# A change to a kernel

A Trainium2 kernel in raw Bass. Each change is traced through the code before it is run; then its result is given, and at the end why.

## The inputs

From the reference program:

~~~python
kernel_name = 'mk_seq_preln_d1_jaxref_r4_332231'
_drawn_inputs = setup_inputs
def setup_inputs(seed: int=0):
    np.random.seed(seed)
    _w = jnp.asarray
    def _L0_attn_setup():
        import jax, jax.numpy as jnp
        import numpy as np
        B, S, QD = (2, 1024, 512)
        H, D = (32, 64)
        INNER = H * D
        key = jax.random.key(seed)
        ks = jax.random.split(key, 6)
        scale = 1.0 / np.sqrt(QD)
        return {'hidden_states': jax.random.normal(ks[0], (B, S, QD), dtype=jnp.float32), 'Wq': jax.random.normal(ks[1], (QD, INNER), dtype=jnp.float32) * scale, 'Wk': jax.random.normal(ks[2], (QD, INNER), dtype=jnp.float32) * scale, 'Wv': jax.random.normal(ks[3], (QD, INNER), dtype=jnp.float32) * scale, 'Wo': jax.random.normal(ks[4], (INNER, QD), dtype=jnp.float32) * (1.0 / np.sqrt(INNER)), 'bo': jax.random.normal(ks[5], (QD,), dtype=jnp.float32) * 0.01}
    _L0_attn_in = _L0_attn_setup()
    def _L0_ffn_setup():
        import jax, jax.numpy as jnp
        import numpy as np
        E, TOP_K, D, H = (8, 2, 512, 352)
        B, S = (2, 512)
        key = jax.random.key(seed)
        ks = jax.random.split(key, 8)
        x = jax.random.normal(ks[0], (B, S, D), dtype=jnp.float32)
        gate_w = jax.random.normal(ks[1], (E, D), dtype=jnp.float32) * (1.0 / np.sqrt(D))
        gate_b = jax.random.normal(ks[2], (E,), dtype=jnp.float32) * 0.01
        bias = jnp.zeros((E,), dtype=jnp.float32)
        w1 = jax.random.normal(ks[3], (E, H, D), dtype=jnp.float32) * (1.0 / np.sqrt(D))
        b1 = jax.random.normal(ks[4], (E, H), dtype=jnp.float32) * 0.01
        w2 = jax.random.normal(ks[5], (E, D, H), dtype=jnp.float32) * (1.0 / np.sqrt(H))
        b2 = jax.random.normal(ks[6], (E, D), dtype=jnp.float32) * 0.01
        return {'x': x, 'gate_w': gate_w, 'gate_b': gate_b, 'bias': bias, 'w1': w1, 'b1': b1, 'w2': w2, 'b2': b2}
    _L0_ffn_in = _L0_ffn_setup()
    _d = {'L0_attn_hidden_states': _L0_attn_in['hidden_states'], 'L0_attn_Wq': _L0_attn_in['Wq'], 'L0_attn_Wk': _L0_attn_in['Wk'], 'L0_attn_Wv': _L0_attn_in['Wv'], 'L0_attn_Wo': _L0_attn_in['Wo'], 'L0_attn_bo': _L0_attn_in['bo'], 'L0_ffn_gate_w': _L0_ffn_in['gate_w'], 'L0_ffn_gate_b': _L0_ffn_in['gate_b'], 'L0_ffn_bias': _L0_ffn_in['bias'], 'L0_ffn_w1': _L0_ffn_in['w1'], 'L0_ffn_b1': _L0_ffn_in['b1'], 'L0_ffn_w2': _L0_ffn_in['w2'], 'L0_ffn_b2': _L0_ffn_in['b2']}
    _x0 = _d['L0_attn_hidden_states']
    _d['L0_attn_hidden_states'] = jax.random.normal(jax.random.fold_in(jax.random.key(seed), 1), (1, 2048, 512), dtype=_x0.dtype)
    del _x0
    return _d
def setup_inputs(seed=0):
    import zlib
    import numpy as np
    out = dict(_drawn_inputs(seed))
    spreads = {'L0_ffn_bias': (0.0, 0.1)}
    factors = {'L0_ffn_b1': 8.0, 'L0_ffn_b2': 8.0}
    for name, (base, spread) in spreads.items():
        noise = np.random.default_rng([zlib.crc32(name.encode()), seed]).standard_normal(out[name].shape)
        drawn = base * np.exp(spread * noise) if base else spread * noise
        out[name] = jnp.asarray(drawn.astype(out[name].dtype))
    for name, factor in factors.items():
        out[name] = (out[name] * factor).astype(out[name].dtype)
    return out
~~~

## The kernel

This version passes the check below. Parts that the changes do not touch are left out, as marked.

~~~python
from contextlib import ExitStack
import concourse.bass as bass
from concourse import mybir
F32 = mybir.dt.float32
F32R = mybir.dt.float32r
BF16 = mybir.dt.bfloat16
F16 = mybir.dt.float16
I32 = mybir.dt.int32
U32 = mybir.dt.uint32
ALU = mybir.AluOpType
ACT = mybir.ActivationFunctionType
AX_X = mybir.AxisListType.X
ds = bass.ds
P = 128
T = 2048
# ... lines 16 to 18 left out
NT = T // P
FB = D // P
CW = 512
# ... lines 22 to 25 left out
E = 8
H = 352
EH = E * H
HB = 3
HR = H - 2 * P
W1T = EH // P
NS = T * 2 // P + E - 1
TW = NS + 1
# ... lines 34 to 37 left out
KB = 1024
BASE = 16512
def block_kernel(nc, x, Wq, Wk, Wv, Wo, bo, gate_w, gate_b, gbias, w1, b1, w2, b2, out):
# ... lines 41 to 98 left out
    topi8 = sb("topi8", E, M0 + 5184, U32)
# ... lines 100 to 108 left out
    eps = sb("eps", 1, M0 + 5824)
    warm = sb("warm", 1, M0 + 5632)
# ... lines 111 to 114 left out
    top = sb("top", NT * E, M0 + 6048)
# ... lines 116 to 118 left out
    tile_expert = sb("tile_expert", TW, M0 + 7392, I32)
    b1T = sb("b1T", HB * E, M0 + 7552)
# ... lines 121 to 124 left out
    w2_hi = sb("w2_hi", E * HB * D, 88 * KB, F32R)
    w2_lo = sb("w2_lo", E * HB * D, 136 * KB, F32R)
    w1_at = [(n * KB) for n in (152, 154, 156, 158, 190, 192, *range(104, 122, 2), 134, 136, 194, 182, 184, 186, 188)]
# ... lines 128 to 134 stand in the diff
    R2 = 196 * KB
    used = [R2]
    def small_sb(name, cols, dt=F32):
        at_ = used[0]
        used[0] += -(-(2 if dt is BF16 else 4) * cols // 32) * 32
        assert used[0] <= R2 + 4 * KB
        return sb(name, cols, at_, dt)
    iota_e = small_sb("iota_e", E)
# ... lines 143 to 145 left out
    iota_p = small_sb("iota_p", 1)
    ebase = small_sb("ebase", E)
    idp = small_sb("idp", NT)
    before = small_sb("before", P, BF16)
    ones_b = small_sb("ones_b", P, BF16)
    cum = [small_sb(f"cum{b}", E, BF16) for b in range(2)]
    mask = [small_sb(f"mask{b}", E, BF16) for b in range(2)]
    hot = [small_sb(f"hot{b}", 2 * E) for b in range(2)]
# ... lines 154 to 159 stand in the diff
    cmp = small_sb("cmp", TW * E)
    small = small_sb("small", 6 * E)
    meta_row = small_sb("meta_row", 1, I32)
    AT_END = 195 * KB + 384
    padt = sb("padt", TW, AT_END)
    add_base = sb("add_base", NS, AT_END + 160)
    same = sb("same", NS, AT_END + 320)
# ... lines 167 to 173 left out
    gate_e = sb("gate_e", TW, M0 + 7840)
# ... lines 175 to 184 left out
    with ExitStack() as ctx:
        def pb(name, n=1):
            return ctx.enter_context(nc.psum_tensor(name, [P, n * 512], F32))
        def sem(name):
            return ctx.enter_context(nc.semaphore(name))
        pA = pb("pA", 4)
        pK = pb("pK", 2)
# ... lines 192 to 265 left out
        dots_done = sem("dots_done")
# ... lines 267 to 274 left out
        topi_done = sem("topi_done")
        top_kept = sem("top_kept")
# ... lines 277 to 281 left out
        w_put = sem("w_put")
        w_hi_ready = sem("w_hi_ready")
        w_lo_ready = sem("w_lo_ready")
        neg_ready = sem("neg_ready")
        w_sub_put = sem("w_sub_put")
        w_act_ready = sem("w_act_ready")
        meta_filled = sem("meta_filled")
        s_meta = [sem(f"s_meta{i}") for i in range(2)]
        s_metain = sem("s_metain")
        meta_src_ready = sem("meta_src_ready")
        route_step = sem("route_step")
        mask_ready = sem("mask_ready")
# ... lines 294 to 299 stand in the diff
        experts_ready = sem("experts_ready")
        after_ready = sem("after_ready")
# ... lines 302 to 304 left out
        gate_step = sem("gate_step")
        exp_ready = sem("exp_ready")
# ... lines 307 to 311 left out
        s_add = [sem(f"s_add{i}") for i in range(2)]
# ... lines 313 to 320 left out
        hT_lo_ready = sem("hT_lo_ready")
        y_put = sem("y_put")
# ... lines 323 to 330 stand in the diff
            if k < W1T:
                return bank.rearrange("p (f n) -> p f n", f=FB), P, \
                    w1_to[:, :].rearrange("p (f n) -> p f n", f=FB)[:, :, k * P:(k + 1) * P]
            e, hb = divmod(k - W1T, HB)
            w = min(P, W2C - hb * P)
            at_ = (e * HB + hb) * D
            return bank[0:w], w, w2_to[0:w, at_:at_ + D]
        WK_SPLIT = ((2, 1), (3, 1), (4, 1), (5, 1), (8, 2), (9, 2), (10, 2), (11, 2), (13, 3), (14, 3), (15, 3), (15, 3))
# ... lines 339 to 345 stand in the diff
        by8 = lambda a: a.rearrange("p (n e) -> p n e", e=E)
        tiles_of, up_to, spare, past = (small[:, i * E:(i + 1) * E] for i in range(4))
        blocks = lambda a: a[:, :].rearrange("p (f n) -> p f n", f=FB)
        gw_bank = (pA[:, 0:512], pA[:, 512:1024], gw_late[:, 2 * D:3 * D])
        m_bank = lambda n: pA[:, 0:512] if isinstance(n, int) and n >= NP - 4 else pX[:, :]
        halves = lambda a: a[:, :].rearrange("p (a n) -> p a n", a=2)
        y_bank = lambda i: pA[:, (i - (NS - 2)) * 512:(i - (NS - 3)) * 512] if isinstance(i, int) and i >= NS - 2 else pK[:, 512:1024]
        @block.sync
        def _(sp):
# ... lines 355 to 376 left out
            def load_pair(n, b):
                sp.dma_start(wv_in[:, b * D:(b + 1) * D].rearrange("p (f n) -> p f n", f=FB),
                             Wv[:, ds(n * P, P)].rearrange("(f p) n -> p f n", p=P)).then_inc(s_wv[b], 16)
                sp.dma_start(wo_in[:, b * D:(b + 1) * D], Wo[ds(n * P, P), :]).then_inc(s_wv[b], 16)
# ... lines 381 to 423 left out
            def next_xnT(t):
                sp.wait_ge(xnT_hi_ready, t + (NC * NT + 2))
                sp.wait_ge(xnT_lo_ready, t + (NC * NT + 2))
                if not isinstance(t, int) or t + 2 < NT:
                    sp.dma_start(xnT_in[:, :], xnT_dram[ds(t + 2, 1)].rearrange("a p n -> (a p) n")).then_inc(s_xnTin, 16)
# ... lines 429 to 434 left out
            def tile_io(t):
# ... lines 436 to 438 left out
                sp.dma_start(out[ds((t - 1) * P, P), :], x2[:, :]).then_inc(x2_stored, 16)
                sp.wait_ge(xb_ready, t + 1)
                sp.dma_start(x_in[:, :], x[ds((t + 1) * P, P), :]).then_inc(s_xin, 16)
                sp.wait_ge(xn2_ready, t)
                sp.dma_start(xn2_dram[ds((t - 1) * P, P), :], xn2[:, :]).then_inc(xn2_stored, 16)
# ... lines 444 to 469 left out
            sp.wait_ge(dots_done, E * (NT - 2))
# ... lines 471 to 479 left out
            sp.wait_ge(w_sub_put, 4)
            load_w2(3)
# ... lines 482 to 490 stand in the diff
            sp.wait_ge(s_add[0], 16 * (NS // 2 + 1))
            sp.wait_ge(s_add[1], 16 * (NS // 2))
            sp.wait_ge(x2_stored, 16 * NT)
            sp.wait_ge(dump_stored, 32)
        @block.gpsimd
        def _(pool):
            pool.memset(ident[:, :], 1.0).then_inc(pool_own, 1)
            pool.wait_ge(pool_own, 1)
            pool.affine_select(ident[:, :], ident[:, :], pattern=[[-1, P]], base=0, channel_multiplier=1,
                               compare_op=ALU.is_equal, fill=0.0).then_inc(ident_ready, 1)
            pool.memset(eps[:, :], EPS).then_inc(consts_ready, 1)
# ... lines 502 to 505 left out
            def link(ins):
                linked[0] += 1
                ins.then_inc(pool_link, 1)
                pool.wait_ge(pool_link, linked[0])
            def keep_xn(t, b):
                pool.wait_ge(xn_ready, t + 1)
                pool.tensor_copy(xn[:, ds(t * D, D)], xn_new[:, b * D:(b + 1) * D]).then_inc(xn_kept, 1)
# ... lines 513 to 520 left out
            def pool_operands(n):
                b = slice(n % 2 * D, (n % 2 + 1) * D)
                pool.wait_ge(operands_hi, n + 1)
                pool.tensor_tensor(wv_lo[:, b], wv_in[:, b], f(wv_hi[:, b]), ALU.subtract).then_inc(wv_lo_ready, 1)
                pool.tensor_tensor(wo_lo[:, b], wo_in[:, b], f(wo_hi[:, b]), ALU.subtract).then_inc(wo_lo_ready, 1)
# ... lines 526 to 535 left out
            def put_xb(t):
# ... lines 537 to 539 left out
                pool.tensor_tensor(xb[:, :], x_in[:, :], bo_b[:, :], ALU.add).then_inc(xb_ready, 1)
# ... lines 541 to 568 left out
            def step(r, i, ins):
                ins.then_inc(route_step, 1)
                pool.wait_ge(route_step, STEPS * r + i)
                pool.nop(nofuse=True)
            def put_mask(r, b, stored):
                pool.wait_ge(top_kept, r + 1)
                pool.nop(nofuse=True)
                step(r, 1, pool.tensor_copy(idx2[b][:, :], topi[:, ds(r * E, 2)]))
# ... lines 577 to 589 stand in the diff
                pool.wait_ge(slot_ready, r + 1)
                step(r, 4, pool.tensor_tensor(pair2(prod), pair2(hot[b]), over2(slot8[b]), ALU.mult))
                step(r, 5, pool.tensor_tensor(pair2(prod)[:, :, 0:4], pair2(prod)[:, :, 0:4], pair2(prod)[:, :, 4:8], ALU.add))
# ... lines 593 to 598 stand in the diff
            put_xb(1)
            put_xb(2)
            put_mask(0, 0, None)
            put_slots(0, 0)
            put_xb(3)
            put_mask(1, 1, None)
            put_slots(1, 1)
            with pool.Fori(2, NT // 2) as h:
# ... lines 607 to 612 left out
            def gather(i):
                if i == 0:
                    pool.wait_ge(ids_ready, 1)
                if i >= 2:
                    pool.wait_ge(gT_put, i - 1)
                pool.indirect_dma_start(xg[:, i % 2 * D:(i % 2 + 1) * D], None, xn2_dram,
                                        bass.IndirectOffsetOnAxis(slot_token[:, i:i + 1].bitcast(U32), 0)).then_inc(s_g[i % 2], 16)
            def add_out(i):
                if i >= 3:
                    other = pool.value_load(add_after[0:1, i - 1:i], min_val=16, max_val=16 * NS)
                if i == NS - 1:
                    last = pool.value_load(add_last[0:1, 0:1], min_val=16, max_val=16 * NS)
                    pool.wait_ge(s_add[i % 2], last)
                    pool.nop(nofuse=True)
                elif i >= 2:
                    pool.wait_ge(s_add[i % 2], 16 * (i // 2))
                if i >= 3:
                    pool.wait_ge(s_add[1 - i % 2], other)
                    pool.nop(nofuse=True)
                elif i >= 1:
                    pool.wait_ge(s_add[1 - i % 2], 16)
                pool.wait_ge(y_ready, i + 1)
                rows = y_last[:, :] if i == NS - 1 else y[:, i % 2 * D:(i % 2 + 1) * D]
                pool.indirect_dma_start(out, bass.IndirectOffsetOnAxis(slot_token[:, i:i + 1].bitcast(U32), 0),
                                        rows, None, bounds_check=T - 1, oob_is_err=False,
                                        compute_op=ALU.add).then_inc(s_add[i % 2], 16)
            def put_b2(e):
                pool.tensor_copy(w2_in[e][:, :].rearrange("p (f n) -> p f n", f=FB)[:, :, H:H + 1],
                                 b2T[:, e * FB:(e + 1) * FB].unsqueeze(2)).then_inc(b2_put, 1)
# ... lines 642 to 649 stand in the diff
                ins.then_inc(table_step, 1)
                pool.wait_ge(table_step, tabled[0])
            def fold(a, n):
                while n > 1:
                    n //= 2
                    tab(pool.tensor_tensor(a[:, :, 0:n], a[:, :, 0:n], a[:, :, n:2 * n], ALU.add))
# ... lines 656 to 660 left out
            pool.wait_ge(dots_done, E * (NT - 2))
# ... lines 662 to 668 left out
            tab(pool.tensor_tensor(row8, past.unsqueeze(1), spare.unsqueeze(1), ALU.mult))
            fold(row8, E)
            tab(pool.tensor_tensor(row8[:, :, 0:1], row8[:, :, 0:1], iota_p[:, :].unsqueeze(1), ALU.add))
            tab(pool.tensor_scalar(meta_row[:, :].unsqueeze(1), row8[:, :, 0:1], float(MROWS - 1), None, ALU.min))
            for b in range(2):
                pool.wait_ge(s_meta[b], 16 * NT)
            pool.indirect_dma_start(meta_in[:, :], None, meta_rows, bass.IndirectOffsetOnAxis(meta_row[:, :].bitcast(U32), 0)
                                    ).then_inc(s_metain, 16)
# ... lines 677 to 696 stand in the diff
            tab(pool.tensor_copy(add_base[:, :], add_iota[:, 0:NS]))
            tab(pool.tensor_tensor(same[:, :], padt[:, 1:TW], padt[:, 0:NS], ALU.subtract))
            tab(pool.tensor_scalar(same[:, :], same[:, :], 0.0, None, ALU.is_equal))
            tab(pool.tensor_tensor(same2[:, 0:1], padt[:, NS - 1:NS], padt[:, NS - 3:NS - 2], ALU.subtract))
            tab(pool.tensor_scalar(padt[:, 0:NS], padt[:, 0:NS], E - 0.5, None, ALU.is_ge))
            tab(pool.tensor_tensor(same[:, 0:NS - 1], same[:, 0:NS - 1], padt[:, 1:NS], ALU.add))
            tab(pool.tensor_scalar(same[:, :], same[:, :], 1.0, -16.0, ALU.min, ALU.mult))
            tab(pool.tensor_scalar(same2[:, 1:2], same2[:, 0:1], 0.0, None, ALU.is_equal))
            tab(pool.tensor_tensor(same[:, :], same[:, :], add_base[:, :], ALU.add))
            tab(pool.tensor_tensor(same2[:, 0:1], same2[:, 1:2], padt[:, NS - 1:NS], ALU.add))
            tab(pool.tensor_scalar(same2[:, 1:2], same2[:, 0:1], 1.0, -16.0, ALU.min, ALU.mult))
            tab(pool.tensor_scalar(add_last[:, :], same2[:, 1:2], float(16 * (NS // 2)), None, ALU.add))
            pool.tensor_copy(add_after[:, :], same[:, :]).then_inc(after_ready, 1)
            pool.wait_ge(after_ready, 1)
            for i in range(3, 5):
                gather(i)
            for i in range(NS):
# ... lines 714 to 719 stand in the diff
                if c == 0:
                    act.wait_ge(s_wk0[b], 16)
# ... lines 722 to 725 left out
            def sqrt_var(t):
                act.wait_ge(var_ready, t + 1)
                nc.scalar.activation(rs[:, 0:1], mv[:, 1:2], ACT.Sqrt, bias=eps[:, :]).then_inc(sqrt_ready, 1)
            def put_xnT(t):
                act.wait_ge(xnT_put, t + 1)
                nc.scalar.copy(xnT[:, ds(t * D, D)], pT[:, :]).then_inc(xnT_ready, 1)
            def split_xnT(n, t, b):
# ... lines 733 to 737 left out
                nc.scalar.copy(xnT_hi[:, b * D:(b + 1) * D], xnT[:, ds(t * D, D)]).then_inc(xnT_hi_ready, 1)
            def split_xn(n, t, b):
                if not (isinstance(n, int) and n < 2):
                    act.wait_ge(a_done, n - 1)
                nc.scalar.copy(xn_hi[:, b * D:(b + 1) * D], xn[:, ds(t * D, D)]).then_inc(xn_hi_ready, 1)
# ... lines 743 to 793 left out
            def act_pair(n, j):
                nc.scalar.copy(blocks(at_hl)[:, :, 0:P], blocks(at)[:, :, j * P:(j + 1) * P])
                nc.scalar.copy(ks_hl[:, 0:P], kacc[:, ds(n * P, P)]).then_inc(c_hi_ready, 1)
# ... lines 797 to 808 left out
            def act_m(n):
                act.wait_ge(m_put, n + 1)
                nc.scalar.copy(m_hi[:, ds(n * D, D)], m_bank(n)).then_inc(m_hi_ready, 1)
# ... lines 812 to 851 left out
            def act_q(m, b):
# ... lines 853 to 855 left out
                nc.scalar.activation(q[:, b * CW:(b + 1) * CW], pK[:, b * 512:(b + 1) * 512], ACT.Relu).then_inc(q_ready, 1)
# ... lines 857 to 862 left out
            def act_qsT(m, b):
# ... lines 864 to 866 left out
                nc.scalar.copy(qsT_hi[:, b * CW:(b + 1) * CW], pA[:, (2 + b) * 512:(3 + b) * 512]).then_inc(qsT_hi_ready, 1)
# ... lines 868 to 926 left out
            def put_xn2T(t):
                act.wait_ge(xn2T_put, t + 1)
                act.wait_ge(meta_filled, 32)
                nc.scalar.copy(xn2T[:, :], pT[:, :]).then_inc(xn2T_ready, 1)
# ... lines 931 to 976 left out
            def w_hi(k):
                act.wait_ge(w_put, k + 1)
                src, rows, dst = w_step(k, w1_hi, w2_hi, w_bank(k))
                nc.scalar.copy(dst, src).then_inc(w_hi_ready, 1)
            def w_act_lo(k):
                act.wait_ge(w_sub_put, PE_STEPS.index(k) + 1)
# ... lines 983 to 1003 stand in the diff
                    act.wait_ge(h_put, i)
                nc.scalar.copy(gT_hi[:, :], pT[:, :]).then_inc(gT_hi_ready, 1)
            def act_h(i):
# ... lines 1007 to 1009 left out
                nc.scalar.copy(h_in[:, :], pK[:, 0:H]).then_inc(h_ready, 1)
            def act_silu(i, e):
# ... lines 1012 to 1014 left out
                for b in range(HB):
                    w = min(P, H - b * P)
                    last = nc.scalar.activation(hT[0:w, b * P:(b + 1) * P], pX[0:w, b * P:(b + 1) * P], ACT.Silu,
                                                bias=b1T[0:w, ds(b * E + e, 1)])
                last.then_inc(hT_ready, 1)
            def act_tile_e(i, e=None, last=False):
                act_h(i)
                if not last:
                    act_gT(i + 1)
# ... lines 1024 to 1041 stand in the diff
        def _(dve):
            def newton_rstd(n):
                dve.wait_ge(sqrt_ready, n + 1)
                nc.vector.reciprocal(rs[:, 1:2], rs[:, 0:1]).then_inc(rstd_step, 1)
                dve.wait_ge(rstd_step, 4 * n + 1)
                nc.vector.tensor_scalar(rs[:, 2:3], mv[:, 1:2], EPS, rs[:, 1:2], ALU.add, ALU.mult).then_inc(rstd_step, 1)
                dve.wait_ge(rstd_step, 4 * n + 2)
                nc.vector.tensor_scalar(rs[:, 3:4], rs[:, 2:3], rs[:, 1:2], -0.5, ALU.mult, ALU.mult).then_inc(rstd_step, 1)
                dve.wait_ge(rstd_step, 4 * n + 3)
                nc.vector.tensor_scalar(rs[:, 4:5], rs[:, 3:4], 1.5, rs[:, 1:2], ALU.add, ALU.mult).then_inc(rstd_step, 1)
# ... lines 1052 to 1059 left out
            def layernorm1(t, b):
# ... lines 1061 to 1065 left out
                normalize(xn_new[:, b * D:(b + 1) * D], xn[:, ds(t * D, D)]).then_inc(xn_ready, 1)
# ... lines 1067 to 1072 left out
            def split_xnT(n, t, b):
                dve.wait_ge(xnT_hi_ready, n + 1)
                s = slice(b * D, (b + 1) * D)
                lo(xnT_lo[:, s], xnT[:, ds(t * D, D)], xnT_hi[:, s]).then_inc(xnT_lo_ready, 1)
            def split_xn(n, t, b):
                dve.wait_ge(xn_hi_ready, n + 1)
                s = slice(b * D, (b + 1) * D)
                lo(xn_lo[:, s], xn[:, ds(t * D, D)], xn_hi[:, s]).then_inc(xn_lo_ready, 1)
# ... lines 1081 to 1086 left out
            def add_k(c, n, b):
# ... lines 1088 to 1092 left out
                nc.vector.scalar_tensor_tensor(out=acc, in0=pK[:, b * 512:(b + 1) * 512], scalar=0.0, in1=acc,
                                               op0=ALU.max, op1=ALU.add).then_inc(kacc_done, 1)
# ... lines 1095 to 1127 left out
            def dve_pair(n, j, b):
# ... lines 1129 to 1135 left out
                lo(ks_hl[:, P:2 * P], kacc[:, ds(n * P, P)], ks_hl[:, 0:P]).then_inc(c_lo_ready, 1)
            def dve_kvT(n):
# ... lines 1138 to 1141 left out
                nc.vector.tensor_tensor(kvT[:, :], pT[:, 0:P], part[:, 0:P], ALU.add).then_inc(kv_ready, 1)
# ... lines 1143 to 1151 left out
            def dve_m(n):
                dve.wait_ge(m_hi_ready, n + 1)
                lo(m_lo[:, ds(n * D, D)], m_bank(n), m_hi[:, ds(n * D, D)]).then_inc(m_lo_ready, 1)
# ... lines 1155 to 1181 left out
            def dve_q(m, c, b):
# ... lines 1183 to 1185 left out
                nc.vector.tensor_tensor(qs[:, b * CW:(b + 1) * CW], q[:, b * CW:(b + 1) * CW], ksum[:, c * CW:(c + 1) * CW],
                                        ALU.mult).then_inc(qk_ready, 1)
                dve.wait_ge(qk_ready, m + 1)
                nc.vector.tensor_reduce(nrm[:, 0:HC], heads(qs[:, b * CW:(b + 1) * CW]), AX_X, ALU.add).then_inc(nsum_ready, 1)
# ... lines 1190 to 1193 left out
            def dve_qsT(m, b):
                dve.wait_ge(qsT_hi_ready, m + 1)
                s = slice(b * CW, (b + 1) * CW)
                lo(qsT_lo[:, s], pA[:, (2 + b) * 512:(3 + b) * 512], qsT_hi[:, s]).then_inc(qsT_lo_ready, 1)
# ... lines 1198 to 1201 left out
            def residual(t):
# ... lines 1203 to 1207 left out
                nc.vector.tensor_tensor(x2[:, :], o, xb[:, :], ALU.add).then_inc(x2_ready, 1)
# ... lines 1209 to 1214 left out
            def dots(t, first, last):
                dve.wait_ge(xn2_ready, t + 1)
                for e in range(first, last):
# ... lines 1218 to 1221 left out
                    else:
                        dve.wait_ge(dots_done, E * t + (e - 1 - E))
                    nc.vector.scalar_tensor_tensor(out=gprod[e % 2][:, :], in0=xn2[:, :], scalar=1.0, in1=w, op0=ALU.mult,
                                                   op1=ALU.mult, accum_out=scores[:, e:e + 1]).then_inc(dots_done, 1)
            def put_scores(t):
# ... lines 1227 to 1229 left out
                else:
                    dve.wait_ge(dots_done, E * t)
                    s = dots_of = scores[:, :]
                nc.vector.tensor_tensor(s, dots_of, gb_b[:, :], ALU.add).then_inc(score_sum, 1)
                dve.wait_ge(score_sum, t + 1)
                nc.vector.tensor_tensor(s, s, gb2_b[:, :], ALU.add).then_inc(score_ready, 1)
# ... lines 1236 to 1240 left out
                nc.vector.max_index(topi8[:, :], top8[:, :], s).then_inc(topi_done, 1)
                nc.vector.tensor_copy(top[:, ds(t * E, E)], top8[:, :])
                dve.wait_ge(topi_done, t + 1)
                nc.vector.tensor_copy(topi[:, ds(t * E, E)], topi8[:, :]).then_inc(top_kept, 1)
# ... lines 1245 to 1283 left out
            nc.vector.tensor_scalar(neg_ident[:, :], ident[:, :], -1.0, None, ALU.mult).then_inc(neg_ready, 1)
            def put_slot8(r, b):
                dve.wait_ge(rank_put, r + 1)
                dve.wait_ge(r_consts, 1)
                nc.vector.tensor_tensor(slot8[b][:, :], pT[:, 0:E], ebase[:, :], ALU.add).then_inc(slot_ready, 1)
# ... lines 1289 to 1326 left out
            def dve_tile(t, b):
                for c in range(NC):
# ... lines 1329 to 1341 left out
                    if c == 3:
                        put_slot8(t - 2, b)
                        dots(t - 1, 0, 4)
            with dve.Fori(2, NT // 2 - 1) as h:
# ... lines 1346 to 1348 left out
            dve_tile(NT - 1, 1)
            dve_qsT(4 * NT - 1, 1)
# ... lines 1351 to 1364 stand in the diff
                c8 = by8(cmp[:, 0:E * E])
                v.tensor_copy(n_e[:, :], pT[:, E:2 * E]).then_inc(tiles_step, 1)
# ... lines 1367 to 1369 left out
                v.tensor_reduce(tiles_of, c16, AX_X, ALU.add).then_inc(tiles_step, 1)
                dve.wait_ge(tiles_step, 3)
# ... lines 1372 to 1390 stand in the diff
            def put_gates():
                dve.wait_ge(exp_ready, 1)
                v.tensor_scalar(far[:, :], gate_e[:, :], 1.0, None, ALU.add).then_inc(gate_sum, 1)
                dve.wait_ge(gate_sum, 1)
                v.reciprocal(slot_gate[:, :], far[:, :]).then_inc(gate_rec, 1)
                v.tensor_tensor(gate_e[:, :], gate_e[:, :], gate_s[:, :], ALU.max).then_inc(gate_rec, 1)
                dve.wait_ge(gate_rec, 2)
                v.tensor_tensor(slot_gate[:, :], gate_e[:, :], slot_gate[:, :], ALU.mult).then_inc(gates_ready, 1)
            def dve_gT(i):
                dve.wait_ge(gT_hi_ready, i + 1)
                lo(gT_lo[:, :], pT[:, :], gT_hi[:, :]).then_inc(gT_lo_ready, 1)
            def dve_hT(i, b):
                dve.wait_ge(hT_ready, i + 1)
                if not (isinstance(i, int) and i < 2):
                    dve.wait_ge(y_put, i - 1)
                v.tensor_copy(hT_hi[b][:, :], hT[:, :]).then_inc(hT_hi_ready, 1)
                dve.wait_ge(hT_hi_ready, i + 1)
                lo(hT_lo[b][:, :], hT[:, :], hT_hi[b][:, :]).then_inc(hT_lo_ready, 1)
            def dve_y(i, b, added):
                dve.wait_ge(y_put, i + 1)
                if not (isinstance(i, int) and i < 2):
# ... lines 1412 to 1426 stand in the diff
                dve_gT(i + 1)
                dve_y(i - 2, i % 2, 0)
                dve_hT(i, i % 2)
            with dve.Fori(2, NS // 2) as h:
                for b in range(2):
                    dve_gT(2 * h + (b + 1))
# ... lines 1433 to 1437 left out
            dve.wait_ge(gT_put, NS - 1)
            dve.wait_ge(y_put, NS)
            v.tensor_scalar(y_last[:, :], y_bank(NS - 1), slot_gate[:, NS - 1:NS], None, ALU.mult).then_inc(y_ready, 1)
        @block.tensor
        def _(pe):
# ... lines 1443 to 1450 left out
            def transpose_xn(t, b):
# ... lines 1452 to 1454 left out
                for i in range(FB):
                    last = nc.tensor.transpose(pT[:, i * P:(i + 1) * P], xn_new[:, b * D + i * P:b * D + (i + 1) * P], ident[:, :])
                last.then_inc(xnT_put, 1)
            def project_k(n, c, b):
# ... lines 1459 to 1461 left out
                for i in range(FB):
                    if isinstance(n, int) and n == 0:
                        pe.wait_ge(wk_lo_ready, i + 1)
                    last = three(pK[:, b * 512:(b + 1) * 512], two((xnT_hi, xnT_lo), b * D + i * P, P),
                                 two((wk_hi, wk_lo), c * (FB * CW) + i * CW, CW), i == 0, i == FB - 1)
                last.then_inc(kproj_done, 1)
            def accumulate_at(n, b, start=False, stop=False):
                pe.wait_ge(xn_lo_ready, n + 1)
                pe.wait_ge(k_lo_ready, n + 1)
                for i in range(FB):
                    last = three(pA[:, i * 512:(i + 1) * 512], two((xn_hi, xn_lo), b * D + i * P, P),
                                 two((k_hi, k_lo), b * CW, CW), start, stop)
                last.then_inc(a_done, 1)
# ... lines 1475 to 1542 left out
            def project_q(m, t, c, b):
# ... lines 1544 to 1552 left out
                for i in range(FB):
                    last = three(pK[:, bank * 512:(bank + 1) * 512], two((xnT_hi, xnT_lo), b * D + i * P, P),
                                 two((wq_hi[c], wq_lo[c]), i * CW, CW), i == 0, i == FB - 1)
                last.then_inc(q_put, 1)
# ... lines 1557 to 1564 left out
            def times_m(m, c, b, o):
# ... lines 1566 to 1568 left out
                for j in range(CB):
                    last = three(o, two((qsT_hi, qsT_lo), b * CW + j * P, P),
                                 two((m_hi, m_lo), (c * CB + j) * D, D), c == 0 and j == 0, c == NC - 1 and j == CB - 1)
                last.then_inc(o_put, 1)
# ... lines 1573 to 1582 left out
            def transpose_xn2(t):
                pe.wait_ge(xn2_ready, t + 1)
                for i in range(FB):
                    last = nc.tensor.transpose(pT[:, i * P:(i + 1) * P], xn2[:, i * P:(i + 1) * P], ident[:, :])
                last.then_inc(xn2T_put, 1)
            def score(n):
                pe.wait_ge(xn2T_ready, n + 1)
                for i in range(FB):
                    last = nc.tensor.matmul(pT[:, 0:E], xn2T[:, i * P:(i + 1) * P], gwT[:, i * E:(i + 1) * E],
                                            start=i == 0, stop=i == FB - 1)
                last.then_inc(score_put, 1)
# ... lines 1594 to 1634 left out
            project_q(11, 2, 3, 0)
            transpose_qs(10, 0)
            times_m(9, 1, 1, pX[:, :])
# ... lines 1638 to 1644 stand in the diff
                nc.tensor.matmul(pT[:, 0:E], before[:, :], mask[b][:, :], start=True, stop=False)
                i = nc.tensor.matmul(pT[:, 0:E], ones_b[:, :], cum[b][:, :], start=False, stop=True)
                if isinstance(r, int) and r == NT - 1:
                    nc.tensor.matmul(pT[:, E:2 * E], ones_b[:, :], mask[b][:, :], start=True, stop=False)
                    i = nc.tensor.matmul(pT[:, E:2 * E], ones_b[:, :], cum[b][:, :], start=False, stop=True)
                i.then_inc(rank_put, 1)
# ... lines 1651 to 1685 left out
            def w_transpose(k):
                if k == 0:
                    pe.wait_ge(s_w1a, 16 * 6)
                    pe.wait_ge(q_ready, NC * NT)
                if k == 2:
                    pe.wait_ge(dots_done, E * (NT - 2))
                if k == 6:
# ... lines 1693 to 1702 stand in the diff
                    pe.wait_ge(b2_put, e + 1)
                raw(k, True).then_inc(w_put, 1)
            def subtract_hi(k):
                pe.wait_ge(w_hi_ready, k + 1)
                raw(k, False)
                dst, rows, hi = w_step(k, w1_hi, w2_hi, w_bank(k))
                nc.tensor.matmul(dst, neg_ident[0:rows, 0:rows], hi, start=False, stop=True).then_inc(w_sub_put, 1)
            w_transpose(0)
            w_transpose(1)
            transpose_qs(4 * NT - 1, 1)
            times_m(4 * NT - 2, 2, 0, pX[:, :])
            times_m(4 * NT - 1, 3, 1, pX[:, :])
            w_transpose(2)
# ... lines 1716 to 1749 stand in the diff
                if not (isinstance(i, int) and i == 0):
                    pe.wait_ge(gT_lo_ready, i)
                for n in range(FB):
                    last = nc.tensor.transpose(pT[:, n * P:(n + 1) * P], xg[:, b * D + n * P:b * D + (n + 1) * P], ident[:, :])
                last.then_inc(gT_put, 1)
            def pe_h(i, e):
# ... lines 1756 to 1758 left out
                for n in range(FB):
                    last = three(pK[:, 0:H], two((gT_hi, gT_lo), n * P, P), two((w1_hi, w1_lo), e * H + n * EH, H),
                                 n == 0, n == FB - 1)
                last.then_inc(h_put, 1)
            def pe_hT(i):
# ... lines 1764 to 1766 left out
                for n in range(HB):
                    w = min(P, H - n * P)
                    last = nc.tensor.transpose(pX[0:w, n * P:(n + 1) * P], h_in[:, n * P:n * P + w], ident[:, :])
                last.then_inc(hT_put, 1)
            def pe_y(i, b, e):
# ... lines 1772 to 1774 left out
                for n in range(HB):
                    w = min(P, W2C - n * P)
                    hs = (hT_hi[b][0:w, n * P:(n + 1) * P], hT_lo[b][0:w, n * P:(n + 1) * P])
                    at_ = e * (HB * D) + n * D
                    last = three(y_bank(i), hs, (w2_hi[0:w, ds(at_, D)], w2_lo[0:w, ds(at_, D)]),
                                 n == 0, n == HB - 1)
                last.then_inc(y_put, 1)
# ... lines 1782 to 1799 stand in the diff
                    i = 2 * h + b
                    pe_h(i, expert(i))
# ... lines 1802 to 1804 left out
            pe_h(NS - 1, expert(NS - 1))
            pe_y(NS - 3, 0, expert(NS - 3))
# ... lines 1807 to 1827 left out
~~~

## The check

Each version is built for the chip and then run in the instruction-level simulator with its race detector on. The run must end, and the outputs must be finite and agree with the reference within bounds. A version can fail by a data race, a semaphore race, a deadlock, NaN or inf, wrong values, a read of memory that it has not written, or a refusal by the build. The simulator fills memory that was never written with NaN and refuses most reads of bytes that still belong to an earlier tile.

## Change 1, to the kernel above

~~~diff
--- before.py
+++ after.py
@@ -128,7 +128,7 @@
     w1_in = [sb(f"w1_in{k}", D, w1_at[k]) for k in range(W1T)]
     W2C = H + 1
     w2_at = [122 * KB, 122 * KB + 5664, 156 * KB + 5664, 156 * KB, 156 * KB + 2 * 5664, 156 * KB + 3 * 5664,
-             184 * KB, 184 * KB + 5664]
+             136 * KB - 5664, 184 * KB - 5664]
     w2_in = [sb(f"w2_in{e}", FB * W2C, w2_at[e]) for e in range(E)]
     meta_src = sb("meta_src", 2 * P, M0 + 1024)
     meta_in = sb("meta_in", 2 * P, M0 + 3072)
@@ -154,6 +154,8 @@
     idx2 = [small_sb(f"idx2{b}", 2) for b in range(2)]
     slot8 = [small_sb(f"slot8{b}", E) for b in range(2)]
     prod = small_sb("prod", 2 * E)
+    last_prod = small_sb("last_prod", E)
+    last_slot = small_sb("last_slot", 2)
     slot_i = [small_sb(f"slot_i{b}", 2, I32) for b in range(2)]
     vals = [small_sb(f"vals{b}", 4) for b in range(2)]
     iota32 = sb("iota32", P, used[0], I32)
@@ -294,6 +296,9 @@
         cum_ready = sem("cum_ready")
         rank_put = sem("rank_put")
         slot_ready = sem("slot_ready")
+        last_mask = sem("last_mask")
+        last_slots = sem("last_slots")
+        last_vals = sem("last_vals")
         table_step = sem("table_step")
         tiles_step = sem("tiles_step")
         up_to_ready = sem("up_to_ready")
@@ -323,8 +328,13 @@
         y_ready = sem("y_ready")
         w1_rows = w1.rearrange("e h d -> (e h) d")
         WSTEPS = W1T + E * HB
-        w_bank = lambda k: (pK, pK, pA, pA, pA, pA)[k % 6][:, (0, 1, 0, 1, 2, 3)[k % 6] * 512:((0, 1, 0, 1, 2, 3)[k % 6] + 1) * 512]
-        PE_STEPS = [*range(6), 11, 15, 19, 22, 25, 31, 37]
+        LATE = 38
+        def w_bank(k):
+            if k >= LATE:
+                return pA[:, (k - LATE) % 4 * 512:((k - LATE) % 4 + 1) * 512]
+            n = (0, 1, 0, 1, 2, 3)[k % 6]
+            return (pK if k % 6 < 2 else pA)[:, n * 512:(n + 1) * 512]
+        PE_STEPS = [*range(8), 14, 19]
         W1_SUBS = sum(k < W1T for k in PE_STEPS)
         DVE_STEPS = [k for k in range(WSTEPS) if k not in PE_STEPS]
         def w_step(k, w1_to, w2_to, bank):
@@ -339,7 +349,7 @@
         wk_blocks = lambda n: [(c, i % FB) for i, (m, c) in enumerate(WK_SPLIT) if m == n]
         WQ_SPLIT = ((2, 1), (2, 3), (3, 1), (3, 2))
         FIRST = ((0, 0), (0, 1), (1, 0), (1, 1), (0, 2), (1, 2), (0, 3), (1, 3))
-        block = ctx.enter_context(nc.Block())
+        block = ctx.enter_context(nc.Block(no_gpsimd_drain=True))
         f = lambda a: a.bitcast(F32)
         wide = lambda a, n: a.unsqueeze(2).to_broadcast([P, a.shape[1], n])
         many = lambda a, n: a.unsqueeze(1).to_broadcast([P, n, a.shape[1]])
@@ -482,9 +492,12 @@
             sp.wait_ge(xn2T_put, 2)
             sp.wait_ge(x2_stored, 16 * NT)
             sp.wait_ge(xn2_stored, 16 * NT)
+            for b in range(2):
+                sp.wait_ge(s_meta[b], 16 * NT)
             load_w2(5)
-            sp.wait_ge(w_put, W1T)
+            sp.wait_ge(w_put, W1T + 2 * HB)
             sp.wait_ge(w_sub_put, W1_SUBS)
+            sp.wait_ge(dots_done, E * (NT - 2))
             sp.wait_ge(s_metain, 16)
             for e in range(6, E):
                 load_w2(e)
@@ -577,13 +590,20 @@
                 pool.tensor_scalar(hot[b][:, 0:E], iota_e[:, :], idx2[b][:, 0:1], None, ALU.is_equal)
                 step(r, 2, pool.tensor_scalar(hot[b][:, E:2 * E], iota_e[:, :], idx2[b][:, 1:2], None, ALU.is_equal))
                 pool.tensor_tensor(mask[b][:, :], hot[b][:, 0:E], hot[b][:, E:2 * E], ALU.add).then_inc(mask_ready, 1)
+                put_vals(r, b, stored)
+            def put_vals(r, b, stored):
                 if stored is not None:
                     pool.wait_ge(s_meta[b], stored)
                     pool.nop(nofuse=True)
                 pool.tensor_copy(vals[b][:, :].rearrange("p (c v) -> p c v", v=2)[:, :, 0],
                                  idp[:, ds(r, 1)].to_broadcast([P, 2]))
                 pool.tensor_tensor(vals[b][:, 1:2], top[:, ds(r * E + 1, 1)], top[:, ds(r * E, 1)], ALU.subtract)
-                step(r, 3, pool.tensor_tensor(vals[b][:, 3:4], top[:, ds(r * E, 1)], top[:, ds(r * E + 1, 1)], ALU.subtract))
+                i = pool.tensor_tensor(vals[b][:, 3:4], top[:, ds(r * E, 1)], top[:, ds(r * E + 1, 1)], ALU.subtract)
+                if isinstance(r, int) and r == NT - 1:
+                    i.then_inc(last_vals, 1)
+                    pool.wait_ge(last_vals, 1)
+                else:
+                    step(r, 3, i)
             def put_slots(r, b):
                 pool.wait_ge(mask_ready, r + 1)
                 pool.tensor_tensor(cum[1 - b][:, :], cum[b][:, :], mask[b][:, :], ALU.add).then_inc(cum_ready, 1)
@@ -593,6 +613,8 @@
                 step(r, 6, pool.tensor_tensor(pair2(prod)[:, :, 0:2], pair2(prod)[:, :, 0:2], pair2(prod)[:, :, 2:4], ALU.add))
                 step(r, 7, pool.tensor_tensor(pair2(prod)[:, :, 0:1], pair2(prod)[:, :, 0:1], pair2(prod)[:, :, 1:2], ALU.add))
                 step(r, 8, pool.tensor_copy(slot_i[b][:, :].unsqueeze(2), pair2(prod)[:, :, 0:1]))
+                put_rows(b)
+            def put_rows(b):
                 for c in range(2):
                     pool.indirect_dma_start(meta_dram, bass.IndirectOffsetOnAxis(slot_i[b][:, c:c + 1].bitcast(U32), 0),
                                             vals[b][:, 2 * c:2 * c + 2], None).then_inc(s_meta[b], 16)
@@ -642,8 +664,10 @@
             pool.wait_ge(q_put, NC * NT)
             put_b2(0)
             put_b2(1)
-            put_mask(NT - 1, 1, 32 * (NT // 2 - 1))
-            put_slots(NT - 1, 1)
+            pool.wait_ge(top_kept, NT)
+            put_vals(NT - 1, 1, 32 * (NT // 2 - 1))
+            pool.wait_ge(last_slots, 1)
+            put_rows(1)
             tabled = [0]
             def tab(ins):
                 tabled[0] += 1
@@ -677,20 +701,20 @@
             tab(pool.tensor_tensor(by8(cmp[:, :]), wide(iota_j[:, :], E), many(up_to, TW), ALU.subtract))
             tab(pool.tensor_scalar(by8(cmp[:, :]), by8(cmp[:, :]), 0.0, None, ALU.is_ge))
             fold(by8(cmp[:, :]), E)
-            pool.wait_ge(w_put, W1T)
+            pool.wait_ge(w_put, W1T + 2 * HB)
             pool.wait_ge(w_sub_put, W1_SUBS)
             tab(pool.tensor_copy(padt[:, :].unsqueeze(2), by8(cmp[:, :])[:, :, 0:1]))
             pool.tensor_scalar(tile_expert[:, :], padt[:, :], float(E - 1), None, ALU.min).then_inc(experts_ready, 1)
             put_b2(6)
             put_b2(7)
             gather(0)
-            gather(1)
             pool.wait_ge(far_ready, 1)
             pool.tensor_scalar(near[:, :], far[:, :], 0.0, -2.0, ALU.max, ALU.mult).then_inc(gate_step, 1)
             pool.wait_ge(gate_step, 1)
             pool.tensor_tensor(gate_e[:, :], near[:, :], far[:, :], ALU.add).then_inc(gate_step, 1)
             pool.tensor_scalar(gate_s[:, :], far[:, :], 0.0, None, ALU.is_le).then_inc(gate_step, 1)
             pool.wait_ge(gate_step, 3)
+            gather(1)
             gather(2)
             pool.wait_ge(experts_ready, 1)
             tab(pool.iota(add_iota[:, :], pattern=[[16, TW // 2], [0, 2]], base=16, channel_multiplier=0))
@@ -714,6 +738,9 @@
                 if i + 5 < NS:
                     gather(i + 5)
                 add_out(i)
+            pool.wait_ge(s_add[0], 16 * (NS // 2 + 1))
+            pool.wait_ge(s_add[1], 16 * (NS // 2))
+            pool.dma_reset()
         @block.scalar
         def _(act):
             def split_wk(c, b):
@@ -983,21 +1010,29 @@
                 src, rows, dst = w_step(k, w1_lo, w2_lo, w_bank(k))
                 nc.scalar.copy(dst, src).then_inc(w_act_ready, 1)
             act.wait_ge(o_put, NC * NT)
-            for k in range(3):
+            for k in range(4):
                 w_hi(k)
             sqrt_var(2 * NT - 1)
-            w_hi(3)
             w_act_lo(0)
             w_act_lo(1)
             w_hi(4)
             w_act_lo(2)
+            put_xn2T(1)
             w_hi(5)
             w_act_lo(3)
-            put_xn2T(1)
-            for k in range(6, WSTEPS - 2):
+            w_hi(6)
+            w_act_lo(4)
+            w_hi(7)
+            w_act_lo(5)
+            for k in range(8, 36):
                 w_hi(k)
                 if k - 2 in PE_STEPS:
                     w_act_lo(k - 2)
+            act.wait_ge(gate_step, 3)
+            nc.scalar.activation(gate_e[:, :], gate_e[:, :], ACT.Exp).then_inc(exp_ready, 1)
+            nc.scalar.activation(warm[:, :], eps[:, :], ACT.Silu)
+            for k in range(36, LATE + 2):
+                w_hi(k)
             def act_gT(i):
                 act.wait_ge(gT_put, i + 1)
                 if not (isinstance(i, int) and i == 0):
@@ -1024,18 +1059,19 @@
                 if e is None:
                     e = act.value_load(tile_expert[0:1, ds(i, 1)], min_val=0, max_val=E - 1)
                 act_silu(i, e)
-            act.wait_ge(w_put, W1T + 3 * (E - 1))
             act_gT(0)
-            for k in range(WSTEPS - 2, WSTEPS):
-                w_hi(k)
-            act.wait_ge(gate_step, 3)
-            nc.scalar.activation(gate_e[:, :], gate_e[:, :], ACT.Exp).then_inc(exp_ready, 1)
+            w_hi(LATE + 2)
+            w_hi(LATE + 3)
             act.wait_ge(experts_ready, 1)
-            first_expert = act.value_load(tile_expert[0:1, 0:1], min_val=0, max_val=E - 1)
+            first_experts = [act.value_load(tile_expert[0:1, i:i + 1], min_val=0, max_val=E - 1) for i in range(2)]
             act.wait_ge(hT_ones, 2)
-            nc.scalar.activation(warm[:, :], eps[:, :], ACT.Silu)
-            act_tile_e(0, first_expert)
-            with act.Fori(1, NS - 1) as i:
+            act_tile_e(0, first_experts[0])
+            w_hi(LATE + 4)
+            w_hi(LATE + 5)
+            act_tile_e(1, first_experts[1])
+            w_hi(LATE + 6)
+            w_hi(LATE + 7)
+            with act.Fori(2, NS - 1) as i:
                 act_tile_e(i)
             act_tile_e(NS - 1, last=True)
         @block.vector
@@ -1351,14 +1387,17 @@
             dots(NT - 2, 4, E)
             put_scores(NT - 2)
             x2_stats(NT - 1)
+            put_slot8(NT - 2, 0)
             layernorm2(NT - 1)
             def w_lo(k):
                 dve.wait_ge(w_hi_ready, k + 1)
+                if k == WSTEPS - HB:
+                    dve.wait_ge(w_put, WSTEPS)
                 src, rows, dst = w_step(k, w1_lo, w2_lo, w_bank(k))
                 hi = w_step(k, w1_hi, w2_hi, w_bank(k))[2]
                 nc.vector.tensor_tensor(dst, src, f(hi), ALU.subtract).then_inc(w_lo_ready, 1)
             v = nc.vector
-            META_AT = 32
+            META_AT = 27
             lo_steps = lambda a, b: [w_lo(k) for k in range(a, b) if k in DVE_STEPS]
             def tiles_per_expert():
                 c16 = cmp[:, 0:E * NT].rearrange("p (e k) -> p e k", e=E)
@@ -1372,19 +1411,38 @@
                 v.tensor_tensor(c8, by8(tri8[:, :]), many(tiles_of, E), ALU.mult).then_inc(tiles_step, 1)
                 dve.wait_ge(tiles_step, 4)
                 v.tensor_reduce(up_to, c8, AX_X, ALU.add).then_inc(up_to_ready, 1)
-            put_slot8(NT - 2, 0)
-            lo_steps(0, 8)
+            def last_step(i, ins):
+                ins.then_inc(last_mask, 1)
+                dve.wait_ge(last_mask, i)
+                dve.nop(nofuse=True)
+            def put_last_mask():
+                dve.wait_ge(cum_ready, NT - 1)
+                dve.wait_ge(topi_done, NT)
+                last_step(1, v.tensor_copy(idx2[1][:, :], topi8[:, 0:2]))
+                last_step(2, v.tensor_scalar(hot[1][:, 0:E], iota_e[:, :], idx2[1][:, 0:1], None, ALU.is_equal))
+                last_step(3, v.tensor_scalar(hot[1][:, E:2 * E], iota_e[:, :], idx2[1][:, 1:2], None, ALU.is_equal))
+                v.tensor_tensor(mask[1][:, :], hot[1][:, 0:E], hot[1][:, E:2 * E], ALU.add).then_inc(last_mask, 1)
+            def put_last_slots():
+                dve.wait_ge(slot_ready, NT)
+                dve.wait_ge(s_meta[1], 32 * (NT // 2 - 1))
+                for c in range(2):
+                    v.scalar_tensor_tensor(out=last_prod[:, :], in0=hot[1][:, c * E:(c + 1) * E], scalar=1.0, in1=slot8[1][:, :],
+                                           op0=ALU.mult, op1=ALU.mult, accum_out=last_slot[:, c:c + 1]).then_inc(last_mask, 1)
+                    dve.wait_ge(last_mask, 5 + c)
+                v.tensor_copy(slot_i[1][:, :], last_slot[:, :]).then_inc(last_slots, 1)
             put_scores(NT - 1)
-            lo_steps(8, 11)
+            put_last_mask()
             put_slot8(NT - 1, 1)
+            put_last_slots()
             tiles_per_expert()
-            lo_steps(11, META_AT)
+            lo_steps(0, META_AT)
             dve.wait_ge(meta_put, 1)
             v.tensor_copy(slot_token[:, :], pX[:, 0:TW]).then_inc(ids_ready, 1)
             v.tensor_copy(far[:, :], pX[:, TW:2 * TW]).then_inc(far_ready, 1)
-            lo_steps(META_AT, WSTEPS - 2)
+            lo_steps(META_AT, 37)
             def hT_fill():
-                dve.wait_ge(w_put, WSTEPS)
+                dve.wait_ge(w_put, W1T)
+                dve.wait_ge(w_sub_put, W1_SUBS)
                 v.memset(hT[96:128, 2 * P:3 * P], 0.0).then_inc(hT_ones, 1)
                 dve.wait_ge(hT_ones, 1)
                 v.memset(hT[96:97, 2 * P:3 * P], 1.0).then_inc(hT_ones, 1)
@@ -1412,15 +1470,19 @@
                     dve.wait_ge(s_add[b], added)
                 v.tensor_scalar(y[:, b * D:(b + 1) * D], y_bank(i), slot_gate[:, ds(i, 1)], None,
                                 ALU.mult).then_inc(y_ready, 1)
+            hT_fill()
             dve_gT(0)
-            for k in range(WSTEPS - 2, WSTEPS):
-                w_lo(k)
-            hT_fill()
+            lo_steps(37, LATE + 3)
             dve_gT(1)
+            w_lo(LATE + 3)
             dve_hT(0, 0)
+            w_lo(LATE + 4)
+            w_lo(LATE + 5)
+            dve_gT(2)
+            w_lo(LATE + 6)
+            dve_hT(1, 1)
+            w_lo(LATE + 7)
             put_gates()
-            dve_gT(2)
-            dve_hT(1, 1)
             dve.wait_ge(gates_ready, 1)
             dve.wait_ge(after_ready, 1)
             for i in range(2, 4):
@@ -1638,7 +1700,10 @@
             score(0)
             def rank(r, b):
                 pe.wait_ge(r_consts, 1)
-                pe.wait_ge(mask_ready, r + 1)
+                if isinstance(r, int) and r == NT - 1:
+                    pe.wait_ge(last_mask, 4)
+                else:
+                    pe.wait_ge(mask_ready, r + 1)
                 if not (isinstance(r, int) and r == 0):
                     pe.wait_ge(cum_ready, r)
                     pe.wait_ge(slot_ready, r)
@@ -1693,10 +1758,11 @@
                     pe.wait_ge(s_w1b, 16 * 9)
                 if k == 15:
                     pe.wait_ge(s_w1c, 16 * 7)
-                if k - 6 in PE_STEPS:
-                    pe.wait_ge(w_act_ready, PE_STEPS.index(k - 6) + 1)
-                elif k - 6 in DVE_STEPS:
-                    pe.wait_ge(w_lo_ready, DVE_STEPS.index(k - 6) + 1)
+                last = k - 4 if k >= LATE + 4 else k - 6
+                if last in PE_STEPS:
+                    pe.wait_ge(w_act_ready, PE_STEPS.index(last) + 1)
+                elif last in DVE_STEPS:
+                    pe.wait_ge(w_lo_ready, DVE_STEPS.index(last) + 1)
                 if k >= W1T and (k - W1T) % HB == 0:
                     e = (k - W1T) // HB
                     pe.wait_ge(s_w2[e], 16)
@@ -1716,34 +1782,30 @@
             w_transpose(3)
             pe.wait_ge(neg_ready, 1)
             subtract_hi(0)
+            rank(NT - 2, 0)
             subtract_hi(1)
             w_transpose(4)
             subtract_hi(2)
             w_transpose(5)
-            subtract_hi(3)
-            rank(NT - 2, 0)
-            w_transpose(6)
             pe.wait_ge(slot_ready, NT - 1)
             transpose_xn2(NT - 1)
+            subtract_hi(3)
+            score(1)
+            w_transpose(6)
             subtract_hi(4)
             w_transpose(7)
             subtract_hi(5)
-            score(1)
-            for k in range(8, 16):
-                w_transpose(k)
-                if k - 2 in PE_STEPS:
-                    subtract_hi(k - 2)
             rank(NT - 1, 1)
             def meta_transpose():
                 pe.wait_ge(s_metain, 16)
                 m = meta_in[0:TW, :].rearrange("p (r v) -> p r v", v=2)
                 nc.tensor.transpose(pX[:, 0:TW], m[:, :, 0], ident[0:TW, 0:TW])
                 nc.tensor.transpose(pX[:, TW:2 * TW], m[:, :, 1], ident[0:TW, 0:TW]).then_inc(meta_put, 1)
-            for k in range(16, WSTEPS - 2):
+            for k in range(8, LATE + 2):
                 w_transpose(k)
                 if k - 2 in PE_STEPS:
                     subtract_hi(k - 2)
-                if k == 35:
+                if k == 31:
                     meta_transpose()
             def pe_gT(i, b):
                 pe.wait_ge(s_g[b], 16 * (i // 2) + 16 if isinstance(i, int) else 8 * i + (16 - 8 * b))
@@ -1782,18 +1844,22 @@
             def expert(i):
                 return pe.value_load(tile_expert[0:1, ds(i, 1)], min_val=0, max_val=E - 1)
             pe_gT(0, 0)
-            for k in range(WSTEPS - 2, WSTEPS):
-                w_transpose(k)
+            w_transpose(LATE + 2)
+            w_transpose(LATE + 3)
             pe.wait_ge(experts_ready, 1)
             first_experts = [expert(i) for i in range(2)]
-            pe.wait_ge(w_lo_ready, len(DVE_STEPS) - 2)
+            pe.wait_ge(w_lo_ready, len([k for k in DVE_STEPS if k < LATE]))
             pe.wait_ge(w_act_ready, len(PE_STEPS))
             pe_h(0, first_experts[0])
             pe_gT(1, 1)
             pe_hT(0)
+            w_transpose(LATE + 4)
+            w_transpose(LATE + 5)
             pe_h(1, first_experts[1])
             pe_gT(2, 0)
             pe_hT(1)
+            w_transpose(LATE + 6)
+            w_transpose(LATE + 7)
             pe.wait_ge(w_lo_ready, len(DVE_STEPS))
             with pe.Fori(1, NS // 2) as h:
                 for b in range(2):
~~~

### Trace

1. Hunks in order.
 - `w2_at[6]`, `w2_at[7]` move to 136 KB - 5664 and 184 KB - 5664.
 - New `last_prod`, `last_slot` in the small region, and semaphores `last_mask`, `last_slots`, `last_vals`.
 - `w_bank` gets a late rotation over pA from `LATE = 38`; `PE_STEPS` becomes 0..7, 14, 19.
 - Block option `no_gpsimd_drain=True`, with pool end waits and `dma_reset`.
 - SP waits before `load_w2(5)` and `load_w2(6..7)`.
 - Pool: `put_mask` and `put_slots` split; the last routing tile goes to VectorE; `gather(1)` moves later; `w_put` wait rises.
 - ScalarE: `w_hi`/`w_act_lo` order, Exp earlier, tiles 0 and 1 peeled.
 - VectorE: `w_lo` gains a `w_put` wait at step 43; `META_AT` goes 32 to 27; `hT_fill` and late `w_lo` move.
 - TensorE: `rank` waits, `w_transpose` back-waits, `meta_transpose` from after k = 35 to after k = 31, late transposes interleaved.

2. Numbers. W1T = 2816/128 = 22, HB = 3, WSTEPS = 46, NS = 39. `W1_SUBS` = 10 and DVE_STEPS has 36 entries. Steps 22 + 3e + hb belong to expert e.

3. Banks. Do late steps collide? Steps 38..41 use pA 0..3, the same as the old k % 6 rule; 42..45 reuse pA 0..3. `last = k - 4 if k >= LATE + 4 else k - 6` makes step 42 wait for the lo of 38 and step 45 for that of 41; step 38 waits for 32, the former tenant of pA 0. pK is left after step 37, and `pe_h(0)` first waits for the 28 lo steps below 38. Closed.

4. Late-order cycle? VectorE runs lo 37..40, gT(1), 41, hT(0), 42, 43, gT(2), 44, hT(1), 45. `w_lo(43)` waits `w_put` 46, so TensorE must pass pe_h(1), pe_gT(2), pe_hT(1) and transposes 44 and 45. Those two need lo 40 and 41, issued earlier; gT(2) needs `gT_lo_ready` 2, from dve_gT(1), earlier. On ScalarE, act_gT(2) needs `gT_put` 3 and `h_put` 2, both ahead on TensorE. No cycle appears in the printed waits.

5. New addresses. `w2_in[6]` spans 133600..139248, inside w2_hi blocks 21..23 (expert 7). `w_hi(43)` waits `w_put` 44, past steps 40..42 that read it. `w2_in[7]` spans 182752..188400, overlapping w2_lo blocks 21..23; `dve.wait_ge(w_put, WSTEPS)` at k = 43 covers steps 43..45. `w2_in[6]` also overlaps `w2_in[1]` (130592..136240); both SP and pool now wait `W1T + 2 * HB` = 28, past expert 1. Closed for printed tenants; what else sat there earlier is in omitted lines.

6. Last routing tile. VectorE computes `mask[1]` and raises `last_mask` to 4; `rank(15, 1)` waits for 4 and `cum_ready` 15. `put_slot8(15)` follows, then `slot_ready` 16 precedes the products. Accumulators raise `last_mask` to 5 and 6, each awaited before the next use. `slot_i[1]` is overwritten only after `s_meta[1]` reaches 224, all earlier scatters of that parity. `put_rows(1)` waits `last_slots`, and `vals` is closed by `last_vals`. `last_slot` is written before it is read.

7. The moved meta barrier. Previously VectorE waited `meta_put` before `w_lo(32)`, and TensorE issued `meta_transpose()` after w_transpose(35). So step 32's lo write also followed transposes 33, 34 and 35. Now META_AT = 27 and the increment follows w_transpose(31). Did any w2_lo write depend on that edge?

8. Overlaps of w2_lo (base 136 KB = 139264, 2048 bytes a block) with raw weights:
 - `w2_in[2]` at 165408: block 12.8 on, lo step 34 on; read by 28..30. Fine.
 - `w2_in[4]` at 171072: block 15.5 on, lo step 37 on; read by 34..36. Fine.
 - `w2_in[5]` at 176736: block 18.3 on, lo step 40 on; read by 37..39. Fine.
 - `w2_in[3]` at 156 KB = 159744: block (159744 - 139264)/2048 = 10 exactly, lo step 32; read by steps 31, 32, 33.

9. So `w_lo(32)` writes 159744..161791 on 128 partitions, and step 33 still has to read `w2_in[3]`. Do the bytes meet? The layout is "p (f n)" with n = 353, as `put_b2` shows. Step 33 is hb = 2, columns 256..352; for f = 0 that is bytes 1024..1411 of the buffer, inside the first 2048. The body of `raw` is left out, but `w_step` for k = 33 fixes expert 3, hb 2, which needs those columns.

10. Is transpose 33 ordered before `w_lo(32)`? `w_lo` waits only `dve.wait_ge(w_hi_ready, k + 1)`, here 33. `w_hi(32)` waits `act.wait_ge(w_put, k + 1)`, also 33, which transpose 32 raises. Transpose 33 raises 34. The new `w_put` wait in `w_lo` applies only at 43. The preceding VectorE wait, `meta_put` 1, covers transposes through 31. ScalarE's `range(8, 36)` loop has no further wait. Transpose 33 waits for lo 27 (33 - 6), which is the first lo step after the barrier, so it is not held behind lo 32, nor lo 32 behind it. The Trainium skill states that engines run in parallel and synchronize only through semaphores. No edge joins these accesses: a TensorE read of SBUF and a VectorE write of the same bytes.

11. Could w2_hi have the same trouble? `w2_in[0]` at 122 KB is block 17, hi step 39; read by 22..24. `w2_in[1]` is block 19.8, later still. Neither matters.

12. Remaining places. Exp on `gate_e` after `gate_step` 3 precedes `put_gates`, which awaits `exp_ready`. The `hT_fill` wait drops to the w1 steps; hT's address is omitted, so nothing is concluded. `gather(1)` is only reordered.

13. Forecast: the late-step peeling and new addresses are covered, but the earlier `meta_put` no longer places `w_lo(32)` after transpose 33. The bytes at 156 KB are then read by TensorE and written by VectorE with no ordering on any schedule. A data-race report is expected first; even if timing usually favours the read, the order is not enforced.

Verdict before the run: it fails with a data race (chance of passing: 12 in 100).

### Result

The version failed with a data race.

~~~text
RaceCondition: Single-core race (core 0)
WRITE(w2_lo_132) without proper synchronization with prior op READ(w2_in3_158) which is PE instruction #3863, but this WRITE is only synchronized with PE instructions through #3862.
Prior Instruction I-8068 :  PE Matmult wait:S[w_lo_ready]>=18 out=[dt.float32@pA_set+512:[[2048, 97], [1, 128]]] in=[dt.float32@ident_97_set:[[128, 128], [1, 128]], dt.float32@w2_in3_158_set+256:[[1412, 128], [1, 97]]] start_tensor_calc=True stop_tensor_calc=False is_transpose=True tile_size=(128, 128) tile_position=(0, 0) 
Current Instruction I-5357 : DVE TensorTensor wait:S[w_hi_ready]>=33 out=[dt.float32r@w2_lo_132_set+5120:[[12288, 128], [1, 512]]] in=[dt.float32@pA_set:[[2048, 128], [1, 512]], dt.float32@w2_hi_131_set+5120:[[12288, 128], [1, 512]]] op=AluOpType.subtract  update:S[w_lo_ready]++1
~~~

## Trying a fix

Steps 7 to 10 found this. PE #3863 is transpose 33, reading w2_in3+256 behind w_lo_ready 18; w2_lo+5120 is block 10, written by `w_lo(32)`. Its w_hi_ready 33 reaches only #3862. It needs w_put 34; the other printed overlaps need nothing more.

~~~diff
--- before.py
+++ after.py
@@ -1392,4 +1392,6 @@
             def w_lo(k):
                 dve.wait_ge(w_hi_ready, k + 1)
+                if k == W1T + 10:
+                    dve.wait_ge(w_put, W1T + 4 * HB)
                 if k == WSTEPS - HB:
                     dve.wait_ge(w_put, WSTEPS)
~~~

W1T + 4 * HB is 34, reached when the last matmul of transpose 33 completes, so all reads of w2_in3 precede the lo write at step 32. Transpose 33 needs lo 27 and meta_transpose needs nothing later than lo 25, so no cycle arises. Lo 33 and 34 already follow w_put 34. A second race may have been hidden: the early hT_fill and the moved buffers touch places whose earlier users are left out. Chance of passing: 82 in 100.

The patched version read memory that it had not written, or went out of bounds.

~~~text
RuntimeError: Attempt to read data for sbuf tensor gate_s_206 (id: 163) accessed memory that's potentially conflicting with
  - hT_hi1_212 (line 47, 
~~~

### A second try, on top of the first

The first race is gone: the run reaches the gates, and a second fault that it hid now shows. The message refuses a read of gate_s_206 because its bytes conflict with hT_hi1_212; the rest of the text is cut. The only printed read of `gate_s` is the `ALU.max` in `put_gates`. Before the change VectorE ran `dve_hT(0, 0)`, `put_gates()`, `dve_gT(2)`, `dve_hT(1, 1)`. The change moved `put_gates()` behind `dve_hT(1, 1)`, whose `v.tensor_copy(hT_hi[b][:, :], hT[:, :])` with b = 1 takes those bytes first. A repair can finish the gate reads before that copy. Putting `put_gates()` just before `dve_hT(1, 1)` restores this order and keeps the peeled late steps. No other printed reader of `gate_s`, or of `far` after the gates, was moved.

~~~diff
--- before.py
+++ after.py
@@ -1483,7 +1483,7 @@
             dve_gT(2)
             w_lo(LATE + 6)
+            put_gates()
             dve_hT(1, 1)
             w_lo(LATE + 7)
-            put_gates()
             dve.wait_ge(gates_ready, 1)
             dve.wait_ge(after_ready, 1)
~~~

Within VectorE the read of `gate_s` now precedes the copy into `hT_hi[1]`, and `gate_rec` is awaited before `put_gates` ends. `exp_ready` comes from an Exp ahead of `w_hi(36)`, and its `gate_step` 3 needs only `far_ready` and earlier steps, so no cycle arises. `gates_ready` is still awaited before the first y. What remains is a third hidden fault: the early `hT_fill` and buffers with left-out addresses. Chance of passing: 84 in 100.

The patched version passed the check.

The pass confirms both hunks together; the move alone was never tested, and the patched version was not run on a chip. The patch cures both faults. It gives up the late place of `put_gates()`: the second copy to `hT_hi` and `w_lo(LATE + 7)` now wait for the gates. "restores this order" holds for the gates before that copy, but not for the whole list: `dve_gT(2)` now precedes them. No further printed place needs mending.

## Why change 1 failed

The first rule is from the Trainium skill's architecture overview: engines run in parallel and only semaphores order them. Before the change, `meta_put` came after transpose 35 and was awaited before `w_lo(32)`, which protected the data of `w2_in[3]` until transpose 33 had read it. A chip has the same hazard; the failing version was not run on one.

The second rule: where two tensors share bytes, the last read of data written through the old one must come before the next write of those bytes through the new one. Both accesses are VectorE's own, and before the change `put_gates()`, which awaits `gate_rec`, stood ahead of `dve_hT(1, 1)`.

The trace in hindsight. Step 10 decided the first fault, with steps 8 and 9 giving the bytes.

One side remark in step 10 is false: "ScalarE's `range(8, 36)` loop has no further wait". `w_act_lo` of 6, 7, 14 and 19 waits `w_sub_put` at k = 8, 9, 16 and 21; none of these reaches transpose 33, so the finding stands.

The trace missed the second fault. Step 12 checked `put_gates` only against Exp and `exp_ready`, and the order in step 4 left it out, though the diff shows it moving behind `dve_hT(1, 1)`. The shared bytes of `gate_s` and `hT_hi[1]` rest on left-out addresses, but the move itself was printed and called for a doubt. Step 1 does not list the move, and step 13 calls the late-step peeling covered, which is false for `put_gates()`.

Steps 5 and 12 left doubts on left-out lines (earlier tenants, the address of `hT`). The patched version keeps those lines, so the simulator met no fault there; this says nothing of a chip.

To carry over. When a change moves a wait and its increment earlier, or moves a read later, list every aliased buffer whose read used to fall before that point, and check that each later overwrite still comes after that read.
